# A change to a kernel

A Trainium2 kernel in raw Bass. Each change is traced through the code before it is run; then its result is given, and at the end why.

## The inputs

The reference program's inputs, by name, type and shape:

~~~text
L0_attn_hidden_states: float32 [4, 512, 256]
L0_attn_norm1_w: float32 [256]
L0_attn_in_proj_w: float32 [256, 1288]
L0_attn_conv_w: float32 [768, 4]
L0_attn_conv_b: float32 [768]
L0_attn_dt_bias: float32 [8]
L0_attn_A_log: float32 [8]
L0_attn_D_param: float32 [8]
L0_attn_mixer_norm_w: float32 [512]
L0_attn_out_proj_w: float32 [512, 256]
L0_attn_norm2_w: float32 [256]
L0_attn_gate_w: float32 [256, 704]
L0_attn_up_w: float32 [256, 704]
L0_attn_down_w: float32 [704, 256]
L0_ffn_gate_w: float32 [256, 8]
L0_ffn_w1: float32 [8, 256, 896]
L0_ffn_w2: float32 [8, 896, 256]
L0_ffn_w3: float32 [8, 256, 896]
~~~

## The kernel

This version passes the check below. Parts that the changes do not touch are left out, as marked.

~~~python
from contextlib import ExitStack
import numpy as np
import concourse.bass as bass
from concourse import mybir
P = 128
SEQS, SEQ = 4, 512
TOKENS = SEQS * SEQ
CH = SEQ // P
D = 256
KD = D // P
INNER = 512
HEADS, HD = 8, 64
STATE = 128
CONV = INNER + 2 * STATE
CB = CONV // P
TAPS = 4
PROJ = 2 * INNER + 2 * STATE + HEADS
INTER = 704
JB = -(-INTER // P)
REST = INTER - (JB - 1) * P
assert 2 * REST == P
E, TOP = 8, 2
M = 896
MB = M // P
HALF = M // 2
TILES = TOKENS * TOP // P + E - 1
LIST = TOKENS // P
SLOT_TILES = E * LIST + TILES - E - LIST + 1
EXPERT = 2 * KD * M + MB * D
EARLY = 2
LN_EPS, RMS_EPS = 1e-5, 1e-6
SERIES = 8
F32 = mybir.dt.float32
I32 = mybir.dt.int32
ALU = mybir.AluOpType
ACT = mybir.ActivationFunctionType
AX = mybir.AxisListType.X
C_ID, C_UPTO, C_AFTER, C_BEFORE, C_ONES = 0, P, 2 * P, 3 * P, 4 * P
C_RANK = 5 * P
C_LISTS = C_RANK + E
C_FULL = C_LISTS + E
C_TILE = C_FULL + LIST
C_ROW = C_TILE + TILES
C_TOKEN = C_ROW + 1
C_POW = C_TOKEN + SEQS * CH
N_CONST = C_POW + 4
V_N1, V_MN, V_N2 = 0, KD, KD + 4
V_CW = V_N2 + KD
V_CB = V_CW + CB * TAPS
V_DTB = V_CB + CB
V_ALOG = V_DTB + HEADS
V_D = V_ALOG + HEADS
N_VEC = V_D + HEADS
def constants():
    c = np.zeros((P, N_CONST), np.float32)
    r = np.arange(P)
    c[:, C_ID:C_ID + P] = np.eye(P)
    c[:, C_UPTO:C_UPTO + P] = r[:, None] <= r[None, :]
    c[:, C_AFTER:C_AFTER + P] = r[:, None] > r[None, :]
    c[:, C_BEFORE:C_BEFORE + P] = r[:, None] < r[None, :]
    c[:, C_ONES:C_ONES + P] = 1.0
# ... lines 62 to 71 left out
class Steps:
    def __init__(self, eng, sem, length):
        self.eng, self.sem, self.length = eng, sem, length
    def start(self, n):
        self.n, self.k = n, 0
    def then(self, ins):
        self.k += 1
        assert self.k <= self.length
        ins.then_inc(self.sem, 1)
        self.eng.wait_ge(self.sem, self.n * self.length + self.k)
    def end(self):
        assert self.k == self.length, (self.k, self.length)
def nth(n, per, k):
    return n * per + (k + 1)
def build(nc, hidden, vecs, consts, empty, in_proj, out_proj, gate_w, up_w, down_w,
          router_w, w1, w2, w3, out):
    xn_rows = nc.dram_tensor("xn_rows", [TOKENS + P, D], F32).ap()
    lists = nc.dram_tensor("lists", [SLOT_TILES * P, 2], F32).ap()
    ctx = ExitStack()
    with ctx:
        def sem(name):
            return ctx.enter_context(nc.semaphore(name))
        COLS = 53200
        big = ctx.enter_context(nc.sbuf_tensor("big", [P, COLS], F32))
        at = [EARLY * EXPERT]
        def cols(*shape):
            n = int(np.prod(shape))
            a = at[0]
            at[0] += n
            assert at[0] <= COLS, at[0]
            v = big[:, a:a + n]
            if len(shape) == 2:
                v = v.rearrange("p (a b) -> p a b", b=shape[1])
            if len(shape) == 3:
                v = v.rearrange("p (a b c) -> p a b c", b=shape[1], c=shape[2])
            return v
# ... lines 108 to 126 left out
        SOON = at[0] // EXPERT
# ... lines 128 to 138 left out
        junk_h = cols(D)
        dec = cols(3, CH, HEADS)
        dtx, dta, dtu, dtd, dtr, dts, dts2, dtq, dtp, dtl, dtv, dA = (cols(CH, HEADS) for _ in range(12))
        st6 = cols(CH, 6)
        mv = cols(CH, 2)
        ve, rs, rr, t4a, t4b, cur_rs, ssy, ry, vy, ssh, rh, vh, ve2, rs2 = (cols(CH) for _ in range(14))
        cur_mv = cols(CH, 2)
        st6b = cols(CH, 6)
        mv2 = cols(CH, 2)
        late_end = at[0]
        at[0] = E * EXPERT
        moe_small = at[0]
        xg = cols(KD * P)
        xT = cols(KD, P)
        sa = cols(2, HALF)
        ha = cols(MB, P)
        hTs = cols(MB, P)
        ys = cols(D)
        at[0] = max(at[0], late_end)
        cst = cols(N_CONST)
        vec = cols(N_VEC)
        wr = cols(KD, E)
        aneg = cols(HEADS)
        zero = cols(D)
        lg, rd, re_, rp, req, rsc, o1, o2, rq, sel, rpos, radr, rt = (cols(CH, E) for _ in range(13))
        rmx, rsum, rrec, rm1, rm2, p1, p2, ps12, pr12 = (cols(CH) for _ in range(9))
        rec = cols(CH, TOP, 2)
        slotf = cols(CH, TOP)
        slot = cols(CH, TOP).bitcast(I32)
        run = cols(E)
        full = cols(E, LIST)
# ... lines 170 to 172 left out
        gn = cols(E)
        ecol = cols(1)
        scol = cols(1)
        rcol = cols(1)
        ridx = cols(1).bitcast(I32)
        ge_row = cols(TILES, E)
        erowf = cols(TILES)
        erow = cols(TILES).bitcast(I32)
        recg = cols(2 * P)
        rec0 = cols(2)
        ids = cols(TILES).bitcast(I32)
        wts = cols(TILES)
        gidx = cols(1).bitcast(I32)
        sidx = cols(1).bitcast(I32)
        ident = cst[:, C_ID:C_ID + P]
        tri_upto = cst[:, C_UPTO:C_UPTO + P]
        tri_after = cst[:, C_AFTER:C_AFTER + P]
        tri_before = cst[:, C_BEFORE:C_BEFORE + P]
        ones = cst[:, C_ONES:C_ONES + P]
        def expert_cols(e, off, n):
            return big[:, bass.ds(e * EXPERT + off, n)]
        ps = ctx.enter_context(nc.psum_tensor("ps", [P, 8 * 512], F32))
        def bank(k, n=1):
            return ps[:, k * 512:(k + n) * 512]
        small_in, win_in, wout_in, wout_scaled, rest_in, x_first, x_rest = map(sem, ("small_in", "win_in", "wout_in", "wout_scaled", "rest_in", "x_first", "x_rest"))
        early_in, expert_in, lists_in, zeroed, pads_out = map(sem, ("early_in", "expert_in", "lists_in", "zeroed", "pads_out"))
        aneg_exp, aneg_ready, run_zero = map(sem, ("aneg_exp", "aneg_ready", "run_zero"))
        ln1_var, ln1_r, h_ready, hT_ps, hT0_taken, hT1_taken = map(sem, ("ln1_var", "ln1_r", "h_ready", "hT_ps", "hT0_taken", "hT1_taken"))
        cur_kept = sem("cur_kept")
        dt_ps, dt_taken, dt_abs, dt_exp, dA_ready, dec_ps, dec_taken = map(sem, ("dt_ps", "dt_taken", "dt_abs", "dt_exp", "dA_ready", "dec_ps", "dec_taken"))
        xbc_ps, tap_done, conv_taken, xc_ready = map(sem, ("xbc_ps", "tap_done", "conv_taken", "xc_ready"))
        z_ps, z_taken = map(sem, ("z_ps", "z_taken"))
        xs_ps, xs_taken, bg_ps, bg_taken, seg_ps, seg_taken = map(sem, ("xs_ps", "xs_taken", "bg_ps", "bg_taken", "seg_ps", "seg_taken"))
        mda_ready, xdt_ready, xdtd_ready, xsd_ready, em_ready = map(sem, ("mda_ready", "xdt_ready", "xdtd_ready", "xsd_ready", "em_ready"))
        off_ps, off_scaled, y_ps, y_taken, s_ps, s_taken, y3_ready, y4_ready, ssy_ready, ry_ready = map(sem, ("off_ps", "off_scaled", "y_ps", "y_taken", "s_ps", "s_taken", "y3_ready", "y4_ready", "ssy_ready", "ry_ready"))
        yT_ps, yT_taken, o_ps, o_taken, xh_ready, ssh_ready, rh_ready = map(sem, ("yT_ps", "yT_taken", "o_ps", "o_taken", "xh_ready", "ssh_ready", "rh_ready"))
        h2_ready, h2T_ps, h2T0_taken, h2T1_taken = map(sem, ("h2_ready", "h2T_ps", "h2T0_taken", "h2T1_taken"))
        gate_ps, gate_taken, up_ps, up_taken, down_ps, down_taken = map(sem, ("gate_ps", "gate_taken", "up_ps", "up_taken", "down_ps", "down_taken"))
        ln2_var, ln2_r, xn_ready, xn_out, x1_out = map(sem, ("ln2_var", "ln2_r", "xn_ready", "xn_out", "x1_out"))
        xnT_ps, xnT_taken, lg_ps, lg_taken = map(sem, ("xnT_ps", "xnT_taken", "lg_ps", "lg_taken"))
        route_d, route_e, sel_ready, pos_ps, pos_taken, rec_ready, rec_out = map(sem, ("route_d", "route_e", "sel_ready", "pos_ps", "pos_taken", "rec_ready", "rec_out"))
        ridx_ready, erow_ready, recg_in, rec0_in, recT_ps, ids_ready = map(sem, ("ridx_ready", "erow_ready", "recg_in", "rec0_in", "recT_ps", "ids_ready"))
        gidx_ready, sidx_ready, xg_in, xT_ps, xT_taken = map(sem, ("gidx_ready", "sidx_ready", "xg_in", "xT_ps", "xT_taken"))
        a_ps, a_taken, b_ps, b_taken, eT_ps, eT0_taken, eT1_taken, yd_ps, yd_taken, y_added = map(sem, ("a_ps", "a_taken", "b_ps", "b_taken", "eT_ps", "eT0_taken", "eT1_taken", "yd_ps", "yd_taken", "y_added"))
        ln1_step, dt_step, conv_step, gm_step, s_step, a_step, ln2_step, route_step, half_step, table_step = map(sem, ("ln1_step", "dt_step", "conv_step", "gm_step", "s_step", "a_step", "ln2_step", "route_step", "half_step", "table_step"))
        pool_ln1, pool_ry, pool_rh = map(sem, ("pool_ln1", "pool_ry", "pool_rh"))
        ALL = slice(0, CH)
        HALVES = ((SEQS - 1, slice(0, CH // 2)), (SEQS, slice(CH // 2, CH)))
        def over_seqs(eng, body):
            body(0, False, True)
            with eng.Fori(1, SEQS - 1) as b:
                body(b, True, True)
            body(SEQS - 1, True, False)
        block = ctx.enter_context(nc.Block())
        @block.sync
        def _(sp):
            xv = hidden.rearrange("(t p) d -> p t d", p=P)
            sp.dma_start(x[:, 0:CH, :], xv[:, 0:CH, :]).then_inc(x_first, 16)
            sp.dma_start(cst, consts).then_inc(small_in, 16)
            sp.dma_start(vec, vecs).then_inc(small_in, 16)
            sp.dma_start(win, in_proj.rearrange("(k p) n -> p k n", p=P)).then_inc(win_in, 16)
            sp.dma_start(wout, out_proj.rearrange("(k p) n -> p k n", p=P)).then_inc(wout_in, 16)
            sp.dma_start(x[:, CH:, :], xv[:, CH:, :]).then_inc(x_rest, 16)
            for w, full_part, half_part in ((gate_w, wgate, 0), (up_w, wup, REST)):
                w = w.rearrange("(k p) n -> p k n", p=P)
                sp.dma_start(full_part, w[:, :, 0:INTER - REST]).then_inc(rest_in, 16)
                sp.dma_start(wlast[:, :, half_part:half_part + REST], w[:, :, INTER - REST:INTER]).then_inc(rest_in, 16)
            sp.dma_start(wdown[:, 0:JB - 1, :], down_w[0:(JB - 1) * P, :].rearrange("(k p) n -> p k n", p=P)).then_inc(rest_in, 16)
            sp.dma_start(wdown[P - REST:P, JB - 1, :], down_w[(JB - 1) * P:INTER, :]).then_inc(rest_in, 16)
            sp.dma_start(wr, router_w.rearrange("(k p) n -> p k n", p=P)).then_inc(rest_in, 16)
            sp.dma_start(lists, empty).then_inc(lists_in, 16)
            sp.wait_ge(zeroed, 1)
            sp.dma_start(xn_rows[TOKENS:, :], zero).then_inc(pads_out, 16)
            sp.dma_start(out[TOKENS:, :], zero).then_inc(pads_out, 16)
            def load_expert(e, done):
                a = e * EXPERT
                for w, off in ((w1, 0), (w3, KD * M)):
                    sp.dma_start(big[:, a + off:a + off + KD * M].rearrange("p (k n) -> p k n", k=KD),
                                 w[e].rearrange("(k p) n -> p k n", p=P)).then_inc(done, 16)
                sp.dma_start(big[:, a + 2 * KD * M:a + EXPERT].rearrange("p (k n) -> p k n", k=MB),
                             w2[e].rearrange("(k p) n -> p k n", p=P)).then_inc(done, 16)
            def load_next(e):
                if e > EARLY:
                    sp.wait_ge(expert_in, 48 * (e - EARLY))
                load_expert(e, expert_in)
            for e in range(EARLY):
                load_expert(e, early_in)
            x1_rows = out[0:TOKENS, :].rearrange("(t p) d -> p t d", p=P)
            xn_tiles = xn_rows[0:TOKENS, :].rearrange("(t p) d -> p t d", p=P)
            def body(b, prev, nxt):
                sp.wait_ge(down_taken, nth(b, CH, CH - 1))
                sp.dma_start(x1_rows[:, bass.ds(b * CH, CH), :], x[:, bass.ds(b * CH, CH), :]).then_inc(x1_out, 16)
                sp.wait_ge(xn_ready, nth(b, 1, 0) if nxt else SEQS + 1)
                sp.dma_start(xn_tiles[:, bass.ds(b * CH, CH), :], xn).then_inc(xn_out, 16)
            body(0, False, True)
            with sp.Fori(1, SEQS - 1) as b:
                body(b, True, True)
            sp.wait_ge(o_taken, SEQS * CH)
            sp.wait_ge(ssy_ready, SEQS * CH)
            for e in range(EARLY, SOON):
                load_next(e)
            body(SEQS - 1, True, False)
            sp.wait_ge(x1_out, 16 * SEQS)
            sp.wait_ge(xn_out, 16 * SEQS)
            sp.wait_ge(lg_ps, SEQS + 1)
            sp.wait_ge(rec_out, 16 * CH * TOP * SEQS)
            sp.dma_start(rec0, lists[0:P, :]).then_inc(rec0_in, 16)
            sp.wait_ge(xg_in, 16 * 2)
            for e in range(SOON, E):
                load_next(e)
            sp.wait_ge(pads_out, 32)
            sp.wait_ge(lists_in, 16)
        @block.tensor
        def _(pe):
            mm = nc.tensor.matmul
            def transposed(out_ap, in_ap, n=P):
                return nc.tensor.transpose(out_ap, in_ap, ident[0:n, 0:n])
            def hT_(n):
                pe.wait_ge(h_ready, nth(n, 1, 0))
                for k in range(KD):
                    for t in range(CH):
                        last = transposed(bank(2 + k)[:, t * P:(t + 1) * P], h[:, t, k * P:(k + 1) * P])
                    last.then_inc(hT_ps, 1)
            def dt_(n):
                pe.wait_ge(hT0_taken, nth(n, 1, 0))
                pe.wait_ge(hT1_taken, nth(n, 1, 0))
                for t in range(CH):
                    for k in range(KD):
                        last = mm(bank(1)[:, t * HEADS:(t + 1) * HEADS], hT[:, k, t * P:(t + 1) * P],
                                  win[:, k, PROJ - HEADS:PROJ], start=(k == 0), stop=(k == KD - 1))
                last.then_inc(dt_ps, 1)
            def dec_(n):
                pe.wait_ge(dA_ready, nth(n, 1, 0))
                for i, tri in enumerate((tri_after, tri_upto, ones)):
                    last = mm(bank(1)[:, i * CH * HEADS:(i + 1) * CH * HEADS], tri,
                              dA.rearrange("p a b -> p (a b)"), start=True, stop=True)
                last.then_inc(dec_ps, 1)
            def xbc_(n, j):
                if j >= 2:
                    pe.wait_ge(conv_taken, nth(n, CB, j - 2))
                for k in range(KD):
                    last = mm(bank(4 + j % 2), win[:, k, INNER + j * P:INNER + (j + 1) * P], hT[:, k, :],
                              start=(k == 0), stop=(k == KD - 1))
                last.then_inc(xbc_ps, 1)
            def z_(b, t):
                if t >= 2:
                    pe.wait_ge(z_taken, nth(b, CH, t - 2))
                elif t == 1:
                    pe.wait_ge(dec_taken, nth(b, 1, 0))
                for k in range(KD):
                    last = mm(bank(t % 2), hT[:, k, t * P:(t + 1) * P], win[:, k, 0:INNER],
                              start=(k == 0), stop=(k == KD - 1))
                last.then_inc(z_ps, 1)
            def front(b, c, prev):
# ... lines 327 to 339 left out
                transposed(bank(3)[:, 0:P], xc[:, 4, l])
                mm(bank(3)[:, P:2 * P], xc[:, 4, l], xc[:, 5, l], start=True, stop=True).then_inc(bg_ps, 1)
            def seg_(b, c, prev):
                pe.wait_ge(mda_ready, nth(b, CH, c))
                if c > 0:
                    pe.wait_ge(seg_taken, nth(b, CH, c - 1))
                elif prev:
                    pe.wait_ge(down_taken, b * CH)
                for i in range(2):
                    last = mm(bank(4 + i), tri_after, mda[:, c % 2, i * 512:(i + 1) * 512], start=True, stop=True)
                last.then_inc(seg_ps, 1)
            def back(b, c, prev):
# ... lines 352 to 356 left out
                else:
                    pe.wait_ge(y_taken, nth(b, CH, c - 1))
                    pe.wait_ge(s_taken, nth(b, CH - 1, c - 1))
                    mm(bank(7), xc[:, 5, l], st, start=True, stop=True).then_inc(off_ps, 1)
                pe.wait_ge(em_ready, nth(b, CH, c))
                pe.wait_ge(xdt_ready, nth(b, CH, c))
# ... lines 363 to 366 left out
                if c < CH - 1:
                    pe.wait_ge(xdtd_ready, nth(b, CH - 1, c))
                    if c == 0 and not prev:
                        pe.wait_ge(z_taken, CH)
                    mm(bank(1), bg[:, c % 2, 0:P], xdtd[:, c % 2, :], start=True, stop=True).then_inc(s_ps, 1)
            def yT_(b, c):
                pe.wait_ge(y4_ready, nth(b, CH, c))
                if c > 0:
                    pe.wait_ge(o_taken, nth(b, CH, c - 1))
                for j in range(4):
                    last = transposed(bank(0)[:, j * P:(j + 1) * P], yb[:, c % 2, j * P:(j + 1) * P])
                last.then_inc(yT_ps, 1)
            def out_(b, c):
                pe.wait_ge(yT_taken, nth(b, CH, c))
                if isinstance(b, int) and b == 0 and c == 0:
                    pe.wait_ge(wout_scaled, 1)
                for k in range(4):
                    last = mm(bank(0)[:, 0:D], yTs[:, k, :], wout[:, k, :], start=(k == 0), stop=(k == 3))
                last.then_inc(o_ps, 1)
            def xnT_(n, t, b):
                if t == 0:
                    pe.wait_ge(xn_ready, nth(n, 1, 0))
                if t < CH - 1:
                    pe.wait_ge(xs_taken, nth(b, CH, t + 1))
                for k in range(KD):
                    last = transposed(bank(2)[:, k * P:(k + 1) * P], xn[:, t, k * P:(k + 1) * P])
                last.then_inc(xnT_ps, 1)
            def logits(n, t, b):
                pe.wait_ge(xnT_taken, nth(n, CH, t))
                pe.wait_ge(bg_taken, nth(b, CH, min(t + 1, CH - 1)))
                for k in range(KD):
                    last = mm(bank(3)[:, D + t * E:D + (t + 1) * E], xnT[:, k, :], wr[:, k, :], start=(k == 0), stop=(k == KD - 1))
                if t == CH - 1:
                    last.then_inc(lg_ps, 1)
            def positions(n, ts=ALL):
                pe.wait_ge(sel_ready, nth(n, 1, 0))
                s = sel[:, ts, :].rearrange("p a b -> p (a b)")
                to = slice(ts.start * E, ts.stop * E)
                mm(bank(6)[:, to], tri_before, s, start=True, stop=True)
                mm(bank(6)[:, CH * E:][:, to], ones, s, start=True, stop=True).then_inc(pos_ps, 1)
            def turn_half(part):
                n, ts = HALVES[part]
                pe.wait_ge(xn_ready, n + 1)
                if part == 1:
                    pe.wait_ge(xnT_taken, (SEQS - 1) * CH + 1)
                for k in range(KD):
                    for t in range(ts.start, ts.stop):
                        last = transposed(bank(2 + k)[:, t * P:(t + 1) * P], xn[:, t, k * P:(k + 1) * P])
                last.then_inc(xnT_ps, 1)
            def half_logits(part):
                n, ts = HALVES[part]
                pe.wait_ge(xnT_taken, (SEQS - 1) * CH + 1 + part)
                for t in range(ts.start, ts.stop):
                    for k in range(KD):
                        last = mm(bank(part)[:, t * E:(t + 1) * E], h2T[:, k, t * P:(t + 1) * P], wr[:, k, :],
                                  start=(k == 0), stop=(k == KD - 1))
                last.then_inc(lg_ps, 1)
# ... lines 424 to 473 left out
            def body(b, prev, nxt):
# ... lines 475 to 530 left out
                for j in range(JB):
                    mlp_up(b, j, nxt)
                    if prev and j == 3:
                        positions(b - 1)
                if nxt:
# ... lines 536 to 545 left out
            half_logits(1)
            for n, ts in HALVES:
                pe.wait_ge(pos_taken, n)
                positions(n, ts)
            pe.wait_ge(recg_in, 16)
            for i in range(2):
                last = transposed(bank(7)[:, i * TILES:(i + 1) * TILES],
                                  recg[0:TILES, :].rearrange("t (s two) -> t two s", two=2)[:, i, :], TILES)
            last.then_inc(recT_ps, 1)
            pe.wait_ge(erow_ready, 1)
            pe.wait_ge(ids_ready, 1)
            pe.wait_ge(early_in, 48 * EARLY)
            def xT_(i):
                pe.wait_ge(xg_in, 16 * (i + 1))
                for k in range(KD):
                    last = transposed(bank(6)[:, k * P:(k + 1) * P], xg[:, k * P:(k + 1) * P])
                last.then_inc(xT_ps, 1)
            def up(e, off, bk, done):
                for k in range(KD):
                    for n in range(2):
                        last = mm(bank(bk + n)[:, 0:HALF], xT[:, k, :], expert_cols(e, off + k * M + n * HALF, HALF),
                                  start=(k == 0), stop=(k == KD - 1))
                last.then_inc(done, 1)
            def hT_turn(i):
                pe.wait_ge(b_taken, i + 1)
                for j in range(MB):
                    last = transposed(bank(4, 2)[:, j * P:(j + 1) * P], ha[:, j, :])
                last.then_inc(eT_ps, 1)
            def down(i, first=False):
                e = pe.value_load(erow[0:1, bass.ds(i, 1)], min_val=0, max_val=E - 1)
                pe.wait_ge(eT0_taken, i + 1)
                pe.wait_ge(eT1_taken, i + 1)
                if not first:
                    pe.wait_ge(yd_taken, i)
                for j in range(MB):
                    last = mm(bank(7)[:, 0:D], hTs[:, j, :], expert_cols(e, 2 * KD * M + j * D, D),
                              start=(j == 0), stop=(j == MB - 1))
                last.then_inc(yd_ps, 1)
            def tile(i, prev, nxt, second=False):
                e = pe.value_load(erow[0:1, bass.ds(i, 1)], min_val=0, max_val=E - 1)
                pe.wait_ge(xT_taken, i + 1)
                if prev:
                    pe.wait_ge(a_taken, i)
                up(e, 0, 0, a_ps)
                if prev:
                    hT_turn(i - 1)
                up(e, KD * M, 2, b_ps)
                if nxt:
                    xT_(i + 1)
                if prev:
                    down(i - 1, second)
            xT_(0)
            tile(0, False, True)
            tile(1, True, True, True)
            with pe.Fori(EARLY, E) as i:
                pe.wait_ge(expert_in, 48 * (i - (EARLY - 1)))
                tile(i, True, True)
            with pe.Fori(E, TILES - 1) as i:
                tile(i, True, True)
            tile(TILES - 1, True, False)
            hT_turn(TILES - 1)
            down(TILES - 1)
        @block.scalar
        def _(act):
            A = nc.scalar.activation
            act.wait_ge(small_in, 32)
            A(aneg, vec[:, V_ALOG:V_ALOG + HEADS], ACT.Exp).then_inc(aneg_exp, 1)
            def hT0(n):
                act.wait_ge(hT_ps, nth(n, 2, 0))
                A(hT[:, 0, :], bank(2), ACT.Copy, scale=vec[:, V_N1:V_N1 + 1]).then_inc(hT0_taken, 1)
            def dt_e(n):
                act.wait_ge(dt_abs, nth(n, 1, 0))
                A(dtu, dta, ACT.Exp, scale=-1.0).then_inc(dt_exp, 1)
            def dec_e(n):
                act.wait_ge(dec_ps, nth(n, 1, 0))
                A(dec.rearrange("p a b c -> p (a b c)"), bank(1)[:, 0:3 * CH * HEADS], ACT.Exp).then_inc(dec_taken, 1)
            def tap(n, j):
                act.wait_ge(xbc_ps, nth(n, CB, j))
                w = V_CW + j * TAPS + TAPS - 1
                A(xc[:, j, :], bank(4 + j % 2), ACT.Identity, scale=vec[:, w:w + 1],
                  bias=vec[:, V_CB + j:V_CB + j + 1]).then_inc(tap_done, 1)
            def conv_silu(n, j):
                act.wait_ge(conv_taken, nth(n, CB, j))
                A(xc[:, j, :], xc[:, j, :], ACT.Silu).then_inc(xc_ready, 1)
            def decay(b, c):
                act.wait_ge(seg_ps, nth(b, CH, c))
                A(em[:, c % 2, :], bank(4, 2), ACT.Exp).then_inc(seg_taken, 1)
            def front(b, c):
                act.wait_ge(xs_ps, nth(b, CH, c))
                if not (isinstance(b, int) and b == 0 and c == 0):
                    act.wait_ge(xdt_ready, b * CH + c)
                    act.wait_ge(xsd_ready, b * CH + c)
                A(xs, bank(2), ACT.Copy).then_inc(xs_taken, 1)
                act.wait_ge(bg_ps, nth(b, CH, c))
                A(bg[:, c % 2, :], bank(3)[:, 0:2 * P], ACT.Copy).then_inc(bg_taken, 1)
            def x_D(b, c):
                act.wait_ge(xs_taken, nth(b, CH, c))
                if not (isinstance(b, int) and b == 0 and c < 2):
                    act.wait_ge(y_taken, b * CH + c - 1)
                for hh in range(HEADS):
                    q = slice(hh * HD, (hh + 1) * HD)
                    last = A(xsd[:, c % 2, q], xs[:, q], ACT.Copy, scale=vec[:, V_D + hh:V_D + hh + 1])
                last.then_inc(xsd_ready, 1)
            def z_silu(b, t):
                act.wait_ge(z_ps, nth(b, CH, t))
                A(sz[:, t, :], bank(t % 2), ACT.Silu).then_inc(z_taken, 1)
            def yT_copy(b, c):
                act.wait_ge(yT_ps, nth(b, CH, c))
                A(yTs.rearrange("p a b -> p (a b)"), bank(0), ACT.Copy).then_inc(yT_taken, 1)
            def xnT_copy(n, t):
                act.wait_ge(xnT_ps, nth(n, CH, t))
                A(xnT.rearrange("p k n -> p (k n)"), bank(2)[:, 0:D], ACT.Copy).then_inc(xnT_taken, 1)
            def logits_copy(n):
                act.wait_ge(lg_ps, nth(n, 1, 0))
                A(lg.rearrange("p a b -> p (a b)"), bank(3)[:, D:D + CH * E], ACT.Copy).then_inc(lg_taken, 1)
            def square_y(b, c):
                act.wait_ge(y4_ready, nth(b, CH, c))
                A(junk_y, yb[:, c % 2, :], ACT.Square, accum_out=ssy[:, c:c + 1]).then_inc(ssy_ready, 1)
            def square_h(b, c):
                act.wait_ge(o_taken, nth(b, CH, c))
                if not (isinstance(b, int) and b == 0 and c == 0):
                    act.wait_ge(ssh_ready, b * CH + c)
                A(junk_h, h1[:, c, :], ACT.Square, accum_out=ssh[:, c:c + 1]).then_inc(ssh_ready, 1)
            def route_exp(n):
                act.wait_ge(route_d, nth(n, 1, 0))
                A(re_, rd, ACT.Exp).then_inc(route_e, 1)
# ... lines 672 to 749 left out
            def xT_copy(i):
                act.wait_ge(xT_ps, i + 1)
                A(xT.rearrange("p k n -> p (k n)"), bank(6)[:, 0:D], ACT.Copy).then_inc(xT_taken, 1)
            def turn_tail(i):
                act.wait_ge(eT_ps, i + 1)
                A(hTs[:, 4:MB, :].rearrange("p a b -> p (a b)"), bank(5)[:, 0:(MB - 4) * P], ACT.Copy).then_inc(eT1_taken, 1)
            def tile(i, prev, nxt):
                act.wait_ge(a_ps, i + 1)
                if prev:
                    act.wait_ge(b_taken, i)
                A(sa, bank(0, 2).rearrange("p (a b) -> p a b", a=2)[:, :, 0:HALF], ACT.Silu).then_inc(a_taken, 1)
                if prev:
                    turn_tail(i - 1)
                if nxt:
                    xT_copy(i + 1)
# ... lines 765 to 771 left out
        def _(v):
            V = nc.vector
            idle = cols(8)
            def pass_wait(k):
                V.memset(idle[:, k:k + 1], 0.0)
            ln1 = Steps(v, ln1_step, 2)
# ... lines 778 to 782 left out
            def ln1_stats(n):
# ... lines 784 to 788 left out
                ln1.then(last)
                pass_wait(0)
                for t in range(CH):
                    last = V.bn_aggr(mv[:, t, :], st6[:, t, :])
# ... lines 793 to 795 left out
            def ln1_h(n):
                v.wait_ge(ln1_r, nth(n, 1, 0))
                for t in range(CH):
                    last = V.tensor_scalar(h[:, t, :], x[:, bass.ds(n * CH + t, 1), :].rearrange("p a d -> p (a d)"),
                                           mv[:, t, 0:1], rr[:, t:t + 1], ALU.subtract, ALU.mult)
                last.then_inc(h_ready, 1)
            def hT1(n):
                v.wait_ge(hT_ps, nth(n, 2, 1))
                V.tensor_scalar(hT[:, 1, :], bank(3), vec[:, V_N1 + 1:V_N1 + 2], None, ALU.mult).then_inc(hT1_taken, 1)
            def dt_abs_(n):
                v.wait_ge(dt_ps, nth(n, 1, 0))
                V.tensor_tensor(dtx, bank(1)[:, 0:CH * HEADS].rearrange("p (a b) -> p a b", b=HEADS),
                                vec[:, V_DTB:V_DTB + HEADS].unsqueeze(1).to_broadcast([P, CH, HEADS]), ALU.add).then_inc(dt_taken, 1)
                v.wait_ge(dt_taken, nth(n, 1, 0))
                V.scalar_tensor_tensor(dta, dtx, -1.0, dtx, ALU.mult, ALU.max).then_inc(dt_abs, 1)
# ... lines 811 to 827 left out
            def conv_taps(n, j):
                conv.start(n * CB + j)
                v.wait_ge(tap_done, nth(n, CB, j))
                for s in range(1, TAPS):
                    w = V_CW + j * TAPS + TAPS - 1 - s
                    last = V.scalar_tensor_tensor(xc[:, j, s:SEQ], bank(4 + j % 2)[:, 0:SEQ - s], vec[:, w:w + 1],
                                                  xc[:, j, s:SEQ], ALU.mult, ALU.add)
                    if s < TAPS - 1:
                        conv.then(last)
                conv.end()
                last.then_inc(conv_taken, 1)
            def heads(a):
                return a.rearrange("p (h q) -> p h q", h=HEADS)
            def over_head(a, n=HD):
                return a.unsqueeze(2).to_broadcast([P, HEADS, n])
            def front(b, c):
                v.wait_ge(bg_taken, nth(b, CH, c))
                V.tensor_tensor(gm[:, c % 2, :], bg[:, c % 2, P:2 * P], tri_upto, ALU.mult).then_inc(gm_step, 1)
                v.wait_ge(gm_step, nth(b, CH, c))
                v.wait_ge(seg_taken, nth(b, CH, c))
                V.tensor_tensor(heads(em[:, c % 2, :]), heads(em[:, c % 2, :]),
                                gm[:, c % 2, :].unsqueeze(1).to_broadcast([P, HEADS, P]), ALU.mult).then_inc(em_ready, 1)
            def off(b, c):
                v.wait_ge(off_ps, nth(b, CH - 1, c - 1))
                V.tensor_tensor(heads(yb[:, c % 2, :]), heads(bank(7)), over_head(dec[:, 1, c, :]), ALU.mult).then_inc(off_scaled, 1)
                if c < CH - 1:
                    V.tensor_tensor(heads(st), heads(st), over_head(dec[:, 2, c, :]), ALU.mult).then_inc(s_step, 1)
            def y_(b, c):
                v.wait_ge(y_ps, nth(b, CH, c))
                if c == 0:
                    v.wait_ge(xsd_ready, nth(b, CH, c))
                    V.tensor_tensor(yb[:, 0, :], xsd[:, 0, :], bank(6), ALU.add).then_inc(y_taken, 1)
                else:
                    v.wait_ge(y3_ready, nth(b, CH - 1, c - 1))
                    V.tensor_tensor(yb[:, c % 2, :], yb[:, c % 2, :], bank(6), ALU.add).then_inc(y_taken, 1)
            def state(b, c):
                if c == 0:
                    v.wait_ge(s_ps, nth(b, CH - 1, c))
                    V.tensor_copy(st, bank(1)).then_inc(s_taken, 1)
                elif c < CH - 1:
                    v.wait_ge(s_step, nth(b, CH - 2, c - 1))
                    v.wait_ge(s_ps, nth(b, CH - 1, c))
                    V.tensor_tensor(st, st, bank(1), ALU.add).then_inc(s_taken, 1)
            def decayed_x(b, c):
                v.wait_ge(xdt_ready, nth(b, CH, c))
                if c == 0:
                    v.wait_ge(dec_taken, nth(b, 1, 0))
                V.tensor_tensor(heads(xdtd[:, c % 2, :]), heads(xdt[:, c % 2, :]), over_head(dec[:, 0, c, :]), ALU.mult).then_inc(xdtd_ready, 1)
            def h1_(b, c):
                V.tensor_scalar(ab, x[:, bass.ds(b * CH + c, 1), :].rearrange("p a d -> p (a d)"),
                                cur_mv[:, c, 0:1], cur_rs[:, c:c + 1], ALU.subtract, ALU.mult).then_inc(a_step, 1)
                v.wait_ge(a_step, nth(b, CH, c))
                v.wait_ge(o_ps, nth(b, CH, c))
                v.wait_ge(ry_ready, nth(b, CH, c))
                V.scalar_tensor_tensor(h1[:, c, :], bank(0)[:, 0:D], ry[:, c:c + 1], ab, ALU.mult, ALU.add).then_inc(o_taken, 1)
                v.wait_ge(o_taken, nth(b, CH, c))
                xt = x[:, bass.ds(b * CH + c, 1), :].rearrange("p a d -> p (a d)")
                V.tensor_tensor(xt, xt, h1[:, c, :], ALU.add).then_inc(xh_ready, 1)
            def xn_(n, ts=ALL, seq=None):
                v.wait_ge(ln2_r, nth(n, 1, 0))
                seq = n if seq is None else seq
                if not (isinstance(seq, int) and seq == 0):
                    v.wait_ge(xn_out, 16 * seq)
                for t in range(ts.start, ts.stop):
                    last = V.tensor_scalar(xn[:, t, :], x[:, bass.ds(seq * CH + t, 1), :].rearrange("p a d -> p (a d)"),
                                           mv2[:, t, 0:1], rs2[:, t:t + 1], ALU.subtract, ALU.mult)
                last.then_inc(xn_ready, 1)
            def over_e(a, ts):
                return a[:, ts].unsqueeze(2).to_broadcast([P, ts.stop - ts.start, E])
            def over_t(a, ts):
                return a.unsqueeze(1).to_broadcast([P, ts.stop - ts.start, E])
            def route_max(n, ts=ALL, first=0, steps=rt_):
                steps.start(n - first)
                v.wait_ge(lg_taken, nth(n, 1, 0))
                steps.then(V.tensor_reduce(rmx[:, ts], lg[:, ts, :], AX, ALU.max))
                V.tensor_tensor(rd[:, ts, :], lg[:, ts, :], over_e(rmx, ts), ALU.subtract).then_inc(route_d, 1)
            def pick(p, most, o, m, ts, steps):
                steps.then(V.tensor_reduce(most[:, ts], p[:, ts, :], AX, ALU.max))
                steps.then(V.tensor_tensor(req[:, ts, :], p[:, ts, :], over_e(most, ts), ALU.is_equal))
                steps.then(V.tensor_tensor(rsc[:, ts, :], req[:, ts, :], over_t(cst[:, C_RANK:C_RANK + E], ts), ALU.mult))
                steps.then(V.tensor_reduce(m[:, ts], rsc[:, ts, :], AX, ALU.max))
                steps.then(V.tensor_tensor(o[:, ts, :], rsc[:, ts, :], over_e(m, ts), ALU.is_equal))
            def route_pick(n, ts=ALL, seq=None, steps=rt_):
                v.wait_ge(route_e, nth(n, 1, 0))
                steps.then(V.tensor_reduce(rsum[:, ts], re_[:, ts, :], AX, ALU.add))
# ... lines 913 to 941 left out
            def add_mlp(b, t):
                xt = x[:, bass.ds(b * CH + t, 1), :].rearrange("p a d -> p (a d)")
                v.wait_ge(down_ps, nth(b, CH, t))
                V.tensor_tensor(xt, xt, bank(4 + t % 2)[:, 0:D], ALU.add).then_inc(down_taken, 1)
                v.wait_ge(down_taken, nth(b, CH, t))
                pass_wait(1)
                V.bn_stats(st6b[:, t, :], xt).then_inc(ln2_step, 1)
            def ln2_stats(b, ts, bns, before=0):
                v.wait_ge(ln2_step, b * (CH + 1) + bns + before)
                pass_wait(2)
                for t in range(ts.start, ts.stop):
                    last = V.bn_aggr(mv2[:, t, :], st6b[:, t, :])
                last.then_inc(ln2_step, 1)
                v.wait_ge(ln2_step, b * (CH + 1) + bns + before + 1)
                V.tensor_scalar_add(ve2[:, ts], mv2[:, ts, 1], LN_EPS).then_inc(ln2_var, 1)
# ... lines 957 to 959 left out
            v.wait_ge(aneg_exp, 1)
            V.tensor_scalar(aneg, aneg, -1.0, None, ALU.mult).then_inc(aneg_ready, 1)
            v.wait_ge(aneg_ready, 1)
            ln1_stats(0)
# ... lines 964 to 970 left out
            def body(b, prev, nxt):
# ... lines 972 to 1014 left out
                v.wait_ge(h2T_ps, nth(b, 2, 1))
                V.tensor_scalar(h2T[:, 1, :], bank(7), vec[:, V_N2 + 1:V_N2 + 2], None, ALU.mult).then_inc(h2T1_taken, 1)
                if nxt:
                    conv_taps(b + 1, 4)
# ... lines 1019 to 1065 left out
            tab.end()
            V.tensor_copy(erow[0:1, :], erowf[0:1, :]).then_inc(erow_ready, 1)
            v.wait_ge(recT_ps, 1)
            V.tensor_copy(ids, bank(7)[:, 0:TILES])
            V.tensor_copy(wts, bank(7)[:, TILES:2 * TILES]).then_inc(ids_ready, 1)
            v.wait_ge(ids_ready, 1)
            def turn_head(i):
                v.wait_ge(eT_ps, i + 1)
                V.tensor_copy(hTs[:, 0:4, :].rearrange("p a b -> p (a b)"), bank(4)).then_inc(eT0_taken, 1)
            def weigh(i, first=False):
                v.wait_ge(yd_ps, i + 1)
                if not first:
                    v.wait_ge(y_added, 16 * i)
                V.tensor_scalar(ys, bank(7)[:, 0:D], wts[:, bass.ds(i, 1)], None, ALU.mult).then_inc(yd_taken, 1)
            def tile(i, prev, second=False):
                if prev:
                    turn_head(i - 1)
                v.wait_ge(b_ps, i + 1)
                v.wait_ge(a_taken, i + 1)
                V.tensor_tensor(ha.rearrange("p a b -> p (a b)").rearrange("p (a b) -> p a b", a=2), sa,
                                bank(2, 2).rearrange("p (a b) -> p a b", a=2)[:, :, 0:HALF], ALU.mult).then_inc(b_taken, 1)
                if prev:
                    weigh(i - 1, second)
# ... lines 1089 to 1095 left out
        def _(g):
            G = nc.gpsimd
            idle = cols(8)
            def pass_wait(k):
                G.tensor_tensor(idle[:, k:k + 1], half[:, 0:1], half[:, 0:1], ALU.add)
            half = cst[:, C_POW:C_POW + 4]
            g_ln1 = Steps(g, pool_ln1, 4)
            def heads(a):
                return a.rearrange("p (h q) -> p h q", h=HEADS)
            def over_head(a, n=HD):
                return a.unsqueeze(2).to_broadcast([P, HEADS, n])
            def ln1_scale(n):
                g.wait_ge(ln1_var, nth(n, 1, 0))
                g_ln1.start(n)
                g_ln1.then(G.tensor_tensor(rs, ve, half, ALU.pow))
                g_ln1.then(G.tensor_tensor(t4a, rs, rs, ALU.mult))
                g_ln1.then(G.tensor_tensor(t4b, t4a, mv[:, :, 1], ALU.mult))
                pass_wait(0)
            def rms_scale(n):
                G.tensor_scalar(t4a, t4b, 1.0, RMS_EPS, ALU.mult, ALU.add).then_inc(pool_rh, 1)
                g.wait_ge(pool_rh, nth(n, 1, 0))
                g_ln1.then(G.tensor_tensor(t4b, t4a, half, ALU.pow))
                g_ln1.end()
                G.tensor_tensor(rr, rs, t4b, ALU.mult).then_inc(ln1_r, 1)
            def masked_dA(n, c):
                g.wait_ge(dA_ready, nth(n, 1, 0))
                if not (isinstance(n, int) and n == 0 and c < 2):
                    g.wait_ge(seg_ps, n * CH + c - 1)
                G.tensor_tensor(heads(mda[:, c % 2, :]), tri_upto.unsqueeze(1).to_broadcast([P, HEADS, P]),
                                over_head(dA[:, c, :], P), ALU.mult).then_inc(mda_ready, 1)
            def scaled_x(b, c):
                g.wait_ge(xs_taken, nth(b, CH, c))
                G.tensor_tensor(heads(xdt[:, c % 2, :]), heads(xs), over_head(dtv[:, c, :]), ALU.mult).then_inc(xdt_ready, 1)
            def plus_x_D(b, c):
                g.wait_ge(xsd_ready, nth(b, CH, c))
                g.wait_ge(off_scaled, nth(b, CH - 1, c - 1))
                G.tensor_tensor(yb[:, c % 2, :], yb[:, c % 2, :], xsd[:, c % 2, :], ALU.add).then_inc(y3_ready, 1)
            def gated(b, c):
                g.wait_ge(y_taken, nth(b, CH, c))
                if c == 0:
                    g.wait_ge(z_taken, nth(b, CH, CH - 1))
                G.tensor_tensor(yb[:, c % 2, :], yb[:, c % 2, :], sz[:, c, :], ALU.mult).then_inc(y4_ready, 1)
            def scale_y(b, c):
                g.wait_ge(ssy_ready, nth(b, CH, c))
                pass_wait(1)
                G.tensor_scalar(vy[:, c:c + 1], ssy[:, c:c + 1], 1.0 / INNER, RMS_EPS, ALU.mult, ALU.add).then_inc(pool_ry, 1)
                g.wait_ge(pool_ry, nth(b, CH + 1, c))
                G.tensor_tensor(ry[:, c:c + 1], vy[:, c:c + 1], half[:, 0:1], ALU.pow).then_inc(ry_ready, 1)
            def scatter(n, ts=ALL):
                g.wait_ge(lists_in, 16)
                g.wait_ge(rec_ready, nth(n, 1, 0))
                if not isinstance(n, int):
                    pass_wait(2)
                for t in range(ts.start, ts.stop):
                    for k in range(TOP):
                        G.indirect_dma_start(lists, bass.IndirectOffsetOnAxis(ap=slot[:, t, k:k + 1], axis=0),
                                             rec[:, t, k, :], None).then_inc(rec_out, 16)
            ln1_scale(0)
            rms_scale(0)
# ... lines 1155 to 1160 left out
            def body(b, prev, nxt):
                scaled_x(b, 0)
                for c in range(CH):
# ... lines 1164 to 1171 left out
                    if nxt and c == 1:
                        ln1_scale(b + 1)
                    if nxt and c == 2:
                        rms_scale(b + 1)
                scale_y(b, CH - 1)
                g.wait_ge(ssh_ready, nth(b, CH, CH - 1))
                pass_wait(3)
                G.tensor_scalar(vh, ssh, 1.0 / D, RMS_EPS, ALU.mult, ALU.add).then_inc(pool_ry, 1)
                g.wait_ge(pool_ry, nth(b, CH + 1, CH))
                G.tensor_tensor(rh, vh, half, ALU.pow).then_inc(rh_ready, 1)
                if nxt:
                    masked_dA(b + 1, 0)
                    masked_dA(b + 1, 1)
                if prev:
                    scatter(b - 1)
                for n, ts in ([(b, ALL)] if nxt else HALVES):
                    g.wait_ge(ln2_var, nth(n, 1, 0))
                    G.tensor_tensor(rs2[:, ts], ve2[:, ts], half[:, ts], ALU.pow).then_inc(ln2_r, 1)
            over_seqs(g, body)
            for n, ts in HALVES:
                scatter(n, ts)
            g.wait_ge(rec_out, 16 * CH * TOP * SEQS)
            g.wait_ge(ridx_ready, 1)
            G.indirect_dma_start(recg[0:TILES, :], None, lists.rearrange("(t s) two -> t (s two)", s=P),
                                 bass.IndirectOffsetOnAxis(ap=ridx[0:TILES, :], axis=0)).then_inc(recg_in, 16)
            g.wait_ge(xn_out, 16 * SEQS)
            g.wait_ge(x1_out, 16 * SEQS)
            g.wait_ge(pads_out, 32)
            def gather(i, first=False):
                G.tensor_copy(gidx, rec0[:, 0:1] if first else ids[:, bass.ds(i, 1)]).then_inc(gidx_ready, 1)
                g.wait_ge(gidx_ready, i + 1)
                pass_wait(4)
                G.indirect_dma_start(xg, None, xn_rows, bass.IndirectOffsetOnAxis(ap=gidx, axis=0)).then_inc(xg_in, 16)
            def add_rows(i, first=False):
                g.wait_ge(yd_taken, i + 1)
                if not first:
                    g.wait_ge(y_added, 16 * i)
                    pass_wait(5)
                G.tensor_copy(sidx, ids[:, bass.ds(i, 1)]).then_inc(sidx_ready, 1)
                g.wait_ge(sidx_ready, i + 1)
                pass_wait(6)
                G.indirect_dma_start(out, bass.IndirectOffsetOnAxis(ap=sidx, axis=0), ys, None,
                                     compute_op=ALU.add, bounds_check=TOKENS + P - 1, oob_is_err=True).then_inc(y_added, 16)
            g.wait_ge(rec0_in, 16)
            gather(0, True)
            g.wait_ge(ids_ready, 1)
            g.wait_ge(xT_ps, 1)
            gather(1)
            g.wait_ge(xT_ps, 2)
            gather(2)
            add_rows(0, True)
            with g.Fori(1, TILES - 2) as i:
                g.wait_ge(xT_ps, i + 2)
                pass_wait(7)
                gather(i + 2)
                add_rows(i)
            add_rows(TILES - 2)
            add_rows(TILES - 1)
            g.wait_ge(y_added, 16 * TILES)
_VECTORS = ("L0_attn_norm1_w", "L0_attn_mixer_norm_w", "L0_attn_norm2_w")
def kernel(**inputs):
    import concourse.bacc as bacc
    from concourse.bass_utils import run_bass_kernel_spmd
    a = {k: np.asarray(v) for k, v in inputs.items()}
    def down_partitions(v):
        return v.reshape(-1, P).T
    def all_partitions(v):
        return np.broadcast_to(v[None, :], (P, v.shape[0]))
    conv_w = a["L0_attn_conv_w"].reshape(CB, P, TAPS).transpose(1, 0, 2).reshape(P, CB * TAPS)
    vecs = np.concatenate(
        [down_partitions(a[n]) for n in _VECTORS]
        + [conv_w, down_partitions(a["L0_attn_conv_b"])]
        + [all_partitions(a[n]) for n in ("L0_attn_dt_bias", "L0_attn_A_log", "L0_attn_D_param")], axis=1)
    consts, empty = constants()
    arrays = {
        "hidden": a["L0_attn_hidden_states"].reshape(TOKENS, D), "vecs": vecs, "consts": consts, "empty": empty,
        "in_proj": a["L0_attn_in_proj_w"], "out_proj": a["L0_attn_out_proj_w"], "gate": a["L0_attn_gate_w"],
        "up": a["L0_attn_up_w"], "down": a["L0_attn_down_w"], "router": a["L0_ffn_gate_w"],
        "w1": a["L0_ffn_w1"], "w2": a["L0_ffn_w2"], "w3": a["L0_ffn_w3"],
    }
    arrays = {f"in_{k}": np.ascontiguousarray(v) for k, v in arrays.items()}
    nc = bacc.Bacc("TRN2", target_bir_lowering=False, num_devices=1)
    args = [nc.dram_tensor(k, v.shape, mybir.dt.from_np(v.dtype), kind="ExternalInput").ap() for k, v in arrays.items()]
    out = nc.dram_tensor("out_rows", (TOKENS + P, D), F32, kind="ExternalOutput").ap()
# ... lines 1256 to 1259 left out
~~~

## The check

Each version is built for the chip and then run in the instruction-level simulator with its race detector on. The run must end, and the outputs must be finite and agree with the reference within bounds. A version can fail by a data race, a semaphore race, a deadlock, NaN or inf, wrong values, a read of memory that it has not written, or a refusal by the build. The simulator fills memory that was never written with NaN and refuses most reads of bytes that still belong to an earlier tile.

## Change 1, to the kernel above

~~~diff
--- before.py
+++ after.py
@@ -148,7 +148,7 @@
         late_end = at[0]
         at[0] = E * EXPERT
         moe_small = at[0]
-        xg = cols(KD * P)
+        xg = cols(2, KD * P)
         xT = cols(KD, P)
         sa = cols(2, HALF)
         ha = cols(MB, P)
@@ -182,7 +182,7 @@
         rec0 = cols(2)
         ids = cols(TILES).bitcast(I32)
         wts = cols(TILES)
-        gidx = cols(1).bitcast(I32)
+        gidx = cols(2).bitcast(I32)
         sidx = cols(1).bitcast(I32)
         ident = cst[:, C_ID:C_ID + P]
         tri_upto = cst[:, C_UPTO:C_UPTO + P]
@@ -555,11 +555,13 @@
             pe.wait_ge(erow_ready, 1)
             pe.wait_ge(ids_ready, 1)
             pe.wait_ge(early_in, 48 * EARLY)
-            def xT_(i):
+            def xT_(i, half):
                 pe.wait_ge(xg_in, 16 * (i + 1))
                 for k in range(KD):
-                    last = transposed(bank(6)[:, k * P:(k + 1) * P], xg[:, k * P:(k + 1) * P])
+                    last = transposed(bank(6)[:, k * P:(k + 1) * P], xg[:, half, k * P:(k + 1) * P])
                 last.then_inc(xT_ps, 1)
+            def expert_of(i):
+                return pe.value_load(erow[0:1, bass.ds(i, 1)], min_val=0, max_val=E - 1)
             def up(e, off, bk, done):
                 for k in range(KD):
                     for n in range(2):
@@ -571,8 +573,7 @@
                 for j in range(MB):
                     last = transposed(bank(4, 2)[:, j * P:(j + 1) * P], ha[:, j, :])
                 last.then_inc(eT_ps, 1)
-            def down(i, first=False):
-                e = pe.value_load(erow[0:1, bass.ds(i, 1)], min_val=0, max_val=E - 1)
+            def down(i, e, first=False):
                 pe.wait_ge(eT0_taken, i + 1)
                 pe.wait_ge(eT1_taken, i + 1)
                 if not first:
@@ -581,8 +582,10 @@
                     last = mm(bank(7)[:, 0:D], hTs[:, j, :], expert_cols(e, 2 * KD * M + j * D, D),
                               start=(j == 0), stop=(j == MB - 1))
                 last.then_inc(yd_ps, 1)
-            def tile(i, prev, nxt, second=False):
-                e = pe.value_load(erow[0:1, bass.ds(i, 1)], min_val=0, max_val=E - 1)
+            def tile(i, half, prev, nxt, second=False):
+                e = expert_of(i)
+                if prev:
+                    e_down = expert_of(i - 1)
                 pe.wait_ge(xT_taken, i + 1)
                 if prev:
                     pe.wait_ge(a_taken, i)
@@ -591,20 +594,22 @@
                     hT_turn(i - 1)
                 up(e, KD * M, 2, b_ps)
                 if nxt:
-                    xT_(i + 1)
-                if prev:
-                    down(i - 1, second)
-            xT_(0)
-            tile(0, False, True)
-            tile(1, True, True, True)
-            with pe.Fori(EARLY, E) as i:
-                pe.wait_ge(expert_in, 48 * (i - (EARLY - 1)))
-                tile(i, True, True)
-            with pe.Fori(E, TILES - 1) as i:
-                tile(i, True, True)
-            tile(TILES - 1, True, False)
+                    xT_(i + 1, 1 - half)
+                if prev:
+                    down(i - 1, e_down, second)
+            xT_(0, 0)
+            tile(0, 0, False, True)
+            tile(1, 1, True, True, True)
+            with pe.Fori(EARLY, E - 1, 2) as i:
+                for half in range(2):
+                    pe.wait_ge(expert_in, 48 * (i + (half - (EARLY - 1))))
+                    tile(i + half, half, True, True)
+            with pe.Fori(E, TILES - 2, 2) as i:
+                for half in range(2):
+                    tile(i + half, half, True, True)
+            tile(TILES - 1, (TILES - 1) % 2, True, False)
             hT_turn(TILES - 1)
-            down(TILES - 1)
+            down(TILES - 1, expert_of(TILES - 1))
         @block.scalar
         def _(act):
             A = nc.scalar.activation
@@ -1197,11 +1202,12 @@
             g.wait_ge(xn_out, 16 * SEQS)
             g.wait_ge(x1_out, 16 * SEQS)
             g.wait_ge(pads_out, 32)
-            def gather(i, first=False):
-                G.tensor_copy(gidx, rec0[:, 0:1] if first else ids[:, bass.ds(i, 1)]).then_inc(gidx_ready, 1)
+            def gather(i, half, first=False):
+                at_half = gidx[:, half:half + 1]
+                G.tensor_copy(at_half, rec0[:, 0:1] if first else ids[:, bass.ds(i, 1)]).then_inc(gidx_ready, 1)
                 g.wait_ge(gidx_ready, i + 1)
                 pass_wait(4)
-                G.indirect_dma_start(xg, None, xn_rows, bass.IndirectOffsetOnAxis(ap=gidx, axis=0)).then_inc(xg_in, 16)
+                G.indirect_dma_start(xg[:, half, :], None, xn_rows, bass.IndirectOffsetOnAxis(ap=at_half, axis=0)).then_inc(xg_in, 16)
             def add_rows(i, first=False):
                 g.wait_ge(yd_taken, i + 1)
                 if not first:
@@ -1213,18 +1219,19 @@
                 G.indirect_dma_start(out, bass.IndirectOffsetOnAxis(ap=sidx, axis=0), ys, None,
                                      compute_op=ALU.add, bounds_check=TOKENS + P - 1, oob_is_err=True).then_inc(y_added, 16)
             g.wait_ge(rec0_in, 16)
-            gather(0, True)
+            gather(0, 0, True)
             g.wait_ge(ids_ready, 1)
+            gather(1, 1)
             g.wait_ge(xT_ps, 1)
-            gather(1)
-            g.wait_ge(xT_ps, 2)
-            gather(2)
+            pass_wait(7)
+            gather(2, 0)
             add_rows(0, True)
-            with g.Fori(1, TILES - 2) as i:
-                g.wait_ge(xT_ps, i + 2)
-                pass_wait(7)
-                gather(i + 2)
-                add_rows(i)
+            with g.Fori(1, TILES - 3, 2) as i:
+                for odd in range(2):
+                    g.wait_ge(xT_ps, i + (odd + 1))
+                    pass_wait(7)
+                    gather(i + (odd + 2), 1 - odd)
+                    add_rows(i + odd)
             add_rows(TILES - 2)
             add_rows(TILES - 1)
             g.wait_ge(y_added, 16 * TILES)
~~~

### Trace

1. Hunks in order.
- `xg = cols(2, KD * P)`: the buffer goes from 256 to 512 columns, and `xT`, `sa`, `ha`, `hTs`, `ys` move up 256 columns.
- `gidx = cols(2)`: one column more.
- PE `xT_(i, half)` reads `xg[:, half, ...]` into bank 6 and waits on `xg_in`. `expert_of` is a new helper.
- `down(i, e, first)` takes the register as an argument. `tile(i, half, ...)` loads both `e` and `e_down` at its top.
- PE loops become `Fori(EARLY, E - 1, 2)` and `Fori(E, TILES - 2, 2)`, each with an inner pair.
- Pool `gather(i, half, first)` uses `gidx[:, half:half+1]` and `xg[:, half, :]`.
- Pool order: `gather(1, 1)` moves ahead of `g.wait_ge(xT_ps, 1)`. `gather(2, 0)` follows that wait. The loop becomes `Fori(1, TILES - 3, 2)` with waits `xT_ps >= i + (odd + 1)`.

2. Space. EXPERT = 2*2*896 + 7*256 = 5376, so the MoE buffers start at 8*5376 = 43008. They now take 512+256+896+896+896+256 = 3712 columns and end at 46720, 256 more than before. `at[0] = max(at[0], late_end)` absorbs some or all of that growth, depending on a `late_end` whose parts are partly left out. The printed persistent columns after it sum to about 2450, ending near 49170 if `late_end` is lower, against COLS = 53200. No total can be formed with the left-out lines, and nothing printed shows an overflow.

3. PE trips. TILES = 4096/128 + 7 = 39. Tiles 0 and 1 are explicit. `Fori(2, 7, 2)` gives i = 2, 4, 6, which is tiles 2..7. `Fori(8, 37, 2)` gives i = 8..36, which is tiles 8..37. Tile 38 is last, with half 38 % 2 = 0. All starts are even, so half equals tile parity. `xT_(i + 1, 1 - half)` reads the opposite half: tile 0 turns tile 1 from half 1, tile 7 turns tile 8 from half 0, and tile 37 turns 38 from half 0. Every tile occurs once.

4. Expert waits. `48 * (i + (half - 1))` is 48 at tile 2, 96 at tile 3 and 288 at tile 7. SP loads six experts on `expert_in`, 48 each, total 288. The last wait can be met.

5. Pool trips. Gathers 0, 1, 2 are explicit with halves 0, 1, 0. `Fori(1, 36, 2)` has i = 1, 3, ..., 35. i = 1 gives gather 3 into half 1 and gather 4 into half 0. i = 35 gives gathers 37 (half 1) and 38 (half 0). `add_rows` covers 0, 1..36, 37, 38. Counts agree: 39 gathers and 39 adds. `gidx_ready` is i + 1 for each gather in order.

6. Register loads. Is `e_down` the right expert? `expert_of(i - 1)` reads `erow`, written once before `erow_ready`, which the PE waited for. `down(i - 1, e_down, second)` uses it in the same tile, and the last `down(TILES - 1, expert_of(TILES - 1))` reads entry 38. Correct.

7. Overwrite of `xg`. Gather 2 writes half 0, which `xT_(0, 0)` reads. The line `g.wait_ge(xT_ps, 1)` stands before it, and `xT_ps` rises on the last transpose of `xT_(0)`. Gather 3 waits for `xT_ps >= 2`, so the read of half 1 is finished. Those reads are protected by completion of the PE instruction.

8. Does the earlier gather 1 hurt the buffers SP overwrites? SP waits `xg_in >= 32` and then loads experts SOON..7. Earlier this implied `xT_ps >= 1`. Now gather 1 follows `ids_ready`, which follows `recT_ps` on the PE, placed after `half_logits(1)` and `positions`. Matmuls complete in program order, so PE work on the older buffers is done by then. The left-out ACT lines cannot be checked. No fault shows in the printed part.

9. Is `xg_in` still unambiguous? `gather` attaches `.then_inc(xg_in, 16)` for both halves, and the PE waits `pe.wait_ge(xg_in, 16 * (i + 1))`. In the old order, gather 1 was issued only after `xT_ps >= 1`, itself behind `xg_in >= 16`: one gather in flight at a time.

10. New order: gather 0 is issued. Next Pool waits for `ids_ready >= 1`. Is that behind gather 0's completion? `ids_ready` comes from the DVE after `recT_ps`, which comes from the PE after `recg_in >= 16`. `recg_in` belongs to the other gather, of `recg`. Nothing in that chain reads `xg_in`. The waits inside gather 1, `gidx_ready >= 2` and a `pass_wait`, concern only Pool copies. Gather 1 can therefore be in flight beside gather 0.

11. Consequence. The Trainium skill (DMA: Bandwidth & Descriptors) says that a DMA's 16 increments come one per engine from engines that finish independently, and that two DMAs in flight on one semaphore let a wait for the first pass on the second's early increments. For example, 12 engines of gather 0 plus 4 of gather 1 make `xg_in` 16. `xT_(0, 0)` then passes while 4 engines' rows of `xg[:, 0, :]` are still missing. Both gathers sit on the Pool queue, but the same page states that one queue does not order completion.

12. Does it heal later? Gather 2 follows `xT_ps >= 1`, hence only `xg_in >= 16`; gather 1 may be unfinished. The PE wait of 32 can be met by increments of gathers 1 and 2 together. In the loop, i = 1 issues gather 3 after `xT_ps >= 2`, with gather 2 possibly outstanding. At i = 35, odd 1, gather 38 follows `xT_ps >= 37`, with gather 37 possibly outstanding. The ambiguity recurs on every tile. `add_rows` waits on `y_added` and `yd_taken` of earlier tiles, which do not cover the newer gather.

13. Does the rest of the kernel share a semaphore this way? `rec_out`, `small_in` and `rest_in` are printed with waits for a full total. `load_next` waits `expert_in >= 48 * (e - EARLY)` before it adds the next expert, so the PE's intermediate counts stay sound. `y_added` is waited for before each new scatter. `xg_in` is the one with intermediate waits for less than the total in flight.

14. Other aspects: `gidx[:, half:half+1]` is a legal `[P, 1]` offset, copied before use behind `gidx_ready`. Overwriting `gidx` half 0 in gather 2 rests on the same ambiguous `xg_in` through `xT_ps`. No wait cycle appears: gather 1 needs only `ids_ready`, which the PE can reach without `xT_`.

15. Weighing. Indices, halves, trip counts and PE-side overwrites close. The open fault is `pe.wait_ge(xg_in, 16 * (i + 1))`, which increments of different gathers can meet; it exists from tile 0 on, whatever the timing. The unfinished read of `xg` is its data-side consequence. The forecast is a semaphore race on `xg_in`, with a data race on `xg` as the nearest alternative report.

Verdict before the run: it fails with a semaphore race (chance of passing: 8 in 100).

### Result

The version failed with a semaphore race.

~~~text
SemaphoreRace: PE (I-1153) waits for semaphore $197 xg_in >= 16, which can be met by Pool (I-4597) (incremented it to 16) and also by Pool (I-4604) (incremented it to 32): on hardware the wait may pass after either.
~~~

## Trying a fix

Steps 9 to 11 found this fault. PE (I-1153) is the `xg_in >= 16` wait of `xT_(0, 0)`; Pool (I-4597) and (I-4604) are gathers 0 and 1. One semaphore per half separates them, since gather `i + 2` follows `xT_ps >= i + 1`. SP's wait for 32 becomes 16 on each.

~~~diff
--- before.py
+++ after.py
@@ -213,5 +213,6 @@
         route_d, route_e, sel_ready, pos_ps, pos_taken, rec_ready, rec_out = map(sem, ("route_d", "route_e", "sel_ready", "pos_ps", "pos_taken", "rec_ready", "rec_out"))
         ridx_ready, erow_ready, recg_in, rec0_in, recT_ps, ids_ready = map(sem, ("ridx_ready", "erow_ready", "recg_in", "rec0_in", "recT_ps", "ids_ready"))
-        gidx_ready, sidx_ready, xg_in, xT_ps, xT_taken = map(sem, ("gidx_ready", "sidx_ready", "xg_in", "xT_ps", "xT_taken"))
+        gidx_ready, sidx_ready, xg0_in, xg1_in, xT_ps, xT_taken = map(sem, ("gidx_ready", "sidx_ready", "xg0_in", "xg1_in", "xT_ps", "xT_taken"))
+        xg_in = (xg0_in, xg1_in)
         a_ps, a_taken, b_ps, b_taken, eT_ps, eT0_taken, eT1_taken, yd_ps, yd_taken, y_added = map(sem, ("a_ps", "a_taken", "b_ps", "b_taken", "eT_ps", "eT0_taken", "eT1_taken", "yd_ps", "yd_taken", "y_added"))
         ln1_step, dt_step, conv_step, gm_step, s_step, a_step, ln2_step, route_step, half_step, table_step = map(sem, ("ln1_step", "dt_step", "conv_step", "gm_step", "s_step", "a_step", "ln2_step", "route_step", "half_step", "table_step"))
@@ -278,5 +279,6 @@
             sp.wait_ge(rec_out, 16 * CH * TOP * SEQS)
             sp.dma_start(rec0, lists[0:P, :]).then_inc(rec0_in, 16)
-            sp.wait_ge(xg_in, 16 * 2)
+            sp.wait_ge(xg0_in, 16)
+            sp.wait_ge(xg1_in, 16)
             for e in range(SOON, E):
                 load_next(e)
@@ -557,5 +559,5 @@
             pe.wait_ge(early_in, 48 * EARLY)
             def xT_(i, half):
-                pe.wait_ge(xg_in, 16 * (i + 1))
+                pe.wait_ge(xg_in[half], 8 * (i + (2 - half)))
                 for k in range(KD):
                     last = transposed(bank(6)[:, k * P:(k + 1) * P], xg[:, half, k * P:(k + 1) * P])
@@ -1208,5 +1210,5 @@
                 g.wait_ge(gidx_ready, i + 1)
                 pass_wait(4)
-                G.indirect_dma_start(xg[:, half, :], None, xn_rows, bass.IndirectOffsetOnAxis(ap=at_half, axis=0)).then_inc(xg_in, 16)
+                G.indirect_dma_start(xg[:, half, :], None, xn_rows, bass.IndirectOffsetOnAxis(ap=at_half, axis=0)).then_inc(xg_in[half], 16)
             def add_rows(i, first=False):
                 g.wait_ge(yd_taken, i + 1)
~~~

`8 * (i + (2 - half))` gives 16 for tiles 0 and 1, 32 for tiles 2 and 3, and 320 for tile 38, equal to each half's gather count. The next gather into a half is ordered after the PE wait on the previous one, so no later increment can meet it. The risks are one more semaphore, a use of `xg_in` in left-out lines, and SP's loads, which no longer stand behind `xT_ps >= 1`. All look small. Chance of passing: 86 in 100.

The patched version passed the check.

The run confirms that the patched version builds and passes; it was not run on a chip. The patch cures the fault and gives up no overlap or part of the change. SP's two waits for 16 were not tested apart from the rest. The forecast counts as a new risk that SP's loads "no longer stand behind `xT_ps >= 1`"; the change had already removed that order, by moving `gather(1, 1)`, not the patch. The counts 16, 32 and 320 are 16 times the number of gathers issued into the half up to that tile, not equal to it: 320 is 16 times the 20 gathers into half 0.

## Why change 1 failed

The deciding rule comes from the DMA page of the Trainium skill: the 16 engines of a DMA finish independently, so a count shared by two transfers in flight may be filled by either. Before the change, `gather(1)` followed `g.wait_ge(xT_ps, 1)`, which itself needed gather 0's full 16. By that page a chip could transpose stale rows too; this was not run.

The trace in hindsight. The forecast before the change was run was right. Steps 10 and 11 decided it.

Step 12 is false: "`add_rows` waits on `y_added` and `yd_taken` of earlier tiles, which do not cover the newer gather". `add_rows(i)` waits `yd_taken >= i + 1`, hence `down(i)`, which the PE issues after `xT_(i+2)`. In the failing version that needs the full 16 * (i + 3), so gather i + 2 has landed before gather i + 3 is issued. So gather 2 is not outstanding at gather 3, nor gather 37 at gather 38, as that step also says. "The ambiguity recurs on every tile" is false too: only the PE waits for 16 and 32 and SP's wait for 32 are ambiguous.

Step 13 is false: "`rest_in` are printed with waits for a full total"; no `rest_in` wait is printed.

Steps 2 and 8 leaned on left-out lines. The patched version keeps the larger buffers and halves and passes, which settles the space doubt of step 2; the doubt of step 8 is about order, not space.

To carry over. When a change such as double buffering lets a second DMA start before the first is known to have landed, check whether both increment one semaphore that is waited on for intermediate counts; follow the issuing engine's other waits to see which transfers really overlap.
